# A change to a kernel

A Trainium2 kernel in Tile for eight cores. Each change is traced through the code before it is run; then its result is given, and at the end why.

## The inputs

From the reference program:

~~~python
kernel_name = 'mk_xattn_ffn_d1_seqx_r8_72af74'
~~~

The reference program's inputs, by name, type and shape, before any split over the cores:

~~~text
x: bfloat16 [4, 512, 128]
ctx_1024: bfloat16 [4, 77, 128]
L0_xattn_Wq: bfloat16 [128, 128]
L0_xattn_Wk: bfloat16 [128, 128]
L0_xattn_Wv: bfloat16 [128, 128]
L0_xattn_gru_wih: bfloat16 [384, 128]
L0_xattn_gru_whh: bfloat16 [384, 128]
L0_xattn_gru_bih: bfloat16 [384]
L0_xattn_gru_bhh: bfloat16 [384]
L0_xattn_slot_norm_w: bfloat16 [128]
L0_xattn_input_norm_w: bfloat16 [128]
L0_ffn_Wg: bfloat16 [128, 8]
L0_ffn_Wu: bfloat16 [8, 128, 256]
L0_ffn_Wd: bfloat16 [8, 256, 128]
L0_ffn_W1: bfloat16 [128, 256]
L0_ffn_W2: bfloat16 [256, 128]
~~~

## The kernel

This version passes the check below.

~~~python
import concourse.bass as bass
import concourse.tile as tile
from concourse import mybir
from concourse.libnrt import (
    PhysicalAddress,
    get_dma_mask_from_physical,
    logical_to_physical_core_id,
)
from concourse.masks import make_identity
F32 = mybir.dt.float32
BF = mybir.dt.bfloat16
ALU = mybir.AluOpType
ACTF = mybir.ActivationFunctionType
AX = mybir.AxisListType
ENG = mybir.EngineType
P = 128
D = 128
M = 77
H = 256
E = 8
SCALE = D ** -0.5
EPS_HI, EPS_LO = 9.98377799987793e-07, 1.622538547962904e-09
LN_SCALE = -0.5 * 4.852030263919617
LN_SET = "natural_log_exp_and_others"
TANH_SET = "exp_and_others"
GELU_SET = "gelu_and_others"
def input_shard_spec():
    return {
        "x": (("core_a", "core_b"), "hbm", None),
        "ctx_1024": (("core_a", "core_b"), None, None),
    }
def route(arm, rank, n, skew=False):
    base = arm.logical - arm.logical % 8
    dst = logical_to_physical_core_id(base + rank, arm.node_id_4, trn_type="TRN2")
    mask = get_dma_mask_from_physical(int(arm) % 128, dst)
    got = [e for e in range(16) if mask >> e & 1]
    got = got[-n:] if skew else got[:n]
    assert len(got) == n
    return PhysicalAddress.from_phys(dst).pnc, sum(1 << e for e in got)
def kernel(tc: tile.TileContext, ins: dict, outs: list) -> None:
    nc = tc.nc
    ins = {k: v[:] for k, v in ins.items()}
    x = ins["x"]
    ctx = ins["ctx_1024"]
    out = outs[0][:]
    V, S, G, T = nc.vector, nc.scalar, nc.gpsimd, nc.tensor
    from contextlib import ExitStack
    es = ExitStack()
    with es:
        es.enter_context(tc.manual_schedule(engines={ENG.PE, ENG.Activation, ENG.DVE, ENG.SP}))
        cst = es.enter_context(tc.sbuf_pool(name="cst", bufs=1))
        wk = es.enter_context(tc.sbuf_pool(name="wk", bufs=2))
        xt = cst.tile([P, 2, D], BF, name="xt")
        ctx_sb = cst.tile([M, D], BF, name="ctx_sb")
        wk_ = cst.tile([P, D], BF, name="wk_")
        wq_ = cst.tile([P, D], BF, name="wq_")
        wv_ = cst.tile([P, D], BF, name="wv_")
        wih = cst.tile([P, 3, D], BF, name="wih")
        whh = cst.tile([P, 3, D], BF, name="whh")
        brow = cst.tile([2, 3, D], BF, name="brow")
        bhn = cst.tile([P, 1], BF, name="bhn")
        wn0 = cst.tile([P, 1], BF, name="wn0")
        wn1 = cst.tile([P, 1], BF, name="wn1")
        wg = cst.tile([P, E], BF, name="wg")
        wu = cst.tile([P, E + 1, 2 * D], BF, name="wu")
        wd = cst.tile([P, E + 1, 2, D], BF, name="wd")
        nc.sync.dma_start(out=xt[:], in_=x[0].rearrange("(t p) d -> p t d", t=2))
        S.dma_start(out=wq_[:], in_=ins["L0_xattn_Wq"])
        nc.sync.dma_start(out=wk_[:], in_=ins["L0_xattn_Wk"])
        nc.sync.dma_start(out=wn1[:], in_=ins["L0_xattn_input_norm_w"].rearrange("(d o) -> d o", o=1))
        S.dma_start(out=ctx_sb[:], in_=ctx[0])
        nc.sync.dma_start(out=wn0[:], in_=ins["L0_xattn_slot_norm_w"].rearrange("(d o) -> d o", o=1))
        nc.sync.dma_start(out=wih[:], in_=ins["L0_xattn_gru_wih"].rearrange("(c p) d -> p c d", p=P))
        nc.sync.dma_start(out=wv_[:], in_=ins["L0_xattn_Wv"])
        nc.sync.dma_start(out=whh[:], in_=ins["L0_xattn_gru_whh"].rearrange("(c p) d -> p c d", p=P))
        nc.sync.dma_start(out=brow[0:1], in_=ins["L0_xattn_gru_bih"].rearrange("(o c d) -> o c d", o=1, c=3))
        nc.sync.dma_start(out=brow[1:2], in_=ins["L0_xattn_gru_bhh"].rearrange("(o c d) -> o c d", o=1, c=3))
        nc.sync.dma_start(out=bhn[:], in_=ins["L0_xattn_gru_bhh"][2 * D : 3 * D].rearrange("(d o) -> d o", o=1))
        nc.sync.dma_start(out=wg[:], in_=ins["L0_ffn_Wg"])
        def load_ffn():
            V.memset(wu[:, 0, 0:2], 0.0)
            nc.sync.dma_start(out=wu[:, 0:E], in_=ins["L0_ffn_Wu"].rearrange("e d f -> d e f"))
            nc.sync.dma_start(out=wu[:, E], in_=ins["L0_ffn_W1"])
            nc.sync.dma_start(out=wd[:, 0:E], in_=ins["L0_ffn_Wd"].rearrange("e (p c) d -> p e c d", c=2))
            nc.sync.dma_start(out=wd[:, E], in_=ins["L0_ffn_W2"].rearrange("(p c) d -> p c d", c=2))
        S.preload_act_table_set(LN_SET)
        idb = cst.tile([P, P], BF, name="idb")
        make_identity(nc, idb[:])
        every = cst.tile([64, 8, 2, 2, D], BF, name="every")
        ones = cst.tile([P, P], BF, name="ones")
        V.memset(ones[:], 1.0)
        rcv = cst.tile([M, 6], F32, name="rcv")
        V.memset(rcv[:], 0.0)
        e1 = cst.tile([P, 2], F32, name="e1")
        V.memset(e1[:, 0:1], 1e-11)
        V.memset(e1[:, 1:2], 1e-5)
        eps6 = cst.tile([P, 1], F32, name="eps6")
        V.memset(eps6[:], 1e-6)
        lns = cst.tile([M, 1], F32, name="lns")
        V.memset(lns[:], LN_SCALE)
        invd = cst.tile([P, P], BF, name="invd")
        V.memset(invd[:], 1.0 / D)
        half = cst.tile([2, H], BF, name="half")
        V.memset(half[:], 0.5)
        onr = cst.tile([2, H], BF, name="onr")
        V.memset(onr[:], 1.0)
        cmat = cst.tile([P, P], BF, name="cmat")
        nhalf = cst.tile([P, 2], F32, name="nhalf")
        V.memset(nhalf[:], -0.5)
        epsr = cst.tile([1, P], F32, name="epsr")
        V.memset(epsr[:], 1.0)
        epl = cst.tile([2, M], BF, name="epl")
        V.memset(epl[:], EPS_LO)
        V.memset(epl[0:1], EPS_HI)
        eps2 = cst.tile([1, 2], F32, name="eps2")
        V.memset(eps2[:], 1e-6)
        snd = cst.tile([M, 6], F32, name="snd")
        G.tensor_copy(every[0:1, 0, 0, 0, 0:1], idb[0:1, 0:1])
        G.memset(every[:].rearrange("q r t u d -> q (r t u d)").bitcast(F32), 0.0)
        cc = es.enter_context(
            tc.collective(replica_groups=[list(range(8))], shared_outs=[rcv[:], every[:]], sems=8)
        )
        def swap(k):
            n = 2
            for arm in tc.SwitchCoreId([ENG.Pool], n=512):
                pnc, mask = route(arm, (arm.logical % 8) ^ 1, n)
                cc.remote_dma(
                    rcv[:, k : k + 1], snd[:, k : k + 1], remote_sem=cc.sems[k],
                    pid=pnc, routing_id=arm.pa.rid, dma_engine_mask=mask,
                )
            cc.wait_inc(cc.sems[k], n, acquire=[rcv[:, k : k + 1]])
        gmat = cst.tile([P, M], BF, name="gmat")
        vw = cst.tile([M, 3 * D], BF, name="vw")
        whT = cst.tile([P, 3, D], BF, name="whT")
        wiT = cst.tile([P, 3, D], BF, name="wiT")
        bm = cst.tile([P, 3 * D], BF, name="bm")
        h16 = cst.tile([P, H], BF, name="h16")
        hhf = cst.tile([P, H], BF, name="hhf")
        xT = cst.tile([P, H], BF, name="xT")
        zh = cst.tile([P, H], BF, name="zh")
        p16 = cst.tile([P, H], BF, name="p16")
        rsc = cst.tile([M, 1], F32, name="rsc")
        rss = cst.tile([M, 1], F32, name="rss")
        ctxs = cst.tile([M, D], BF, name="ctxs")
        ctxT2 = cst.tile([P, M], BF, name="ctxT2")
        wgf = cst.tile([P, E], F32, name="wgf")
        bhh_n = cst.tile([P, 1], F32, name="bhh_n")
        sl = [slice(t * P, (t + 1) * P) for t in range(2)]
        def reorder(dst, src):
            V.tensor_copy(
                dst[:].rearrange("p (t u q) -> p t u q", t=2, u=2),
                src[:].rearrange("p (t q u) -> p t u q", t=2, u=2),
            )
        ps1_cm = tc.psum_pool(name="ps1", bufs=1)
        ps1 = ps1_cm.__enter__()
        def bank(tag, shape, dt=F32):
            return ps1.tile(shape, dt, name="ps_" + tag, tag=tag)
        wide = ones[:].rearrange("p (o d) -> p o d", o=1).broadcast_to([P, 4, P])
        def warm(n):
            for _ in range(n):
                T.matmul(idle[:], ones[:], wide, start=True, stop=True)
        idle = bank("c", [P, 4, P])
        warm(6)
        ap = bank("r1", [P, D])
        T.matmul(ap[:], wk_[:], wq_[:], start=True, stop=True)
        st = cst.tile([P, 2, 6], F32, name="st")
        ag = cst.tile([P, 2, 2], F32, name="ag")
        for t in range(2):
            V.bn_stats(st[:, t], xt[:, t])
        for t in range(2):
            V.bn_aggr(ag[:, t], st[:, t])
        lva = cst.tile([P, 2, 2], F32, name="lva")
        vr = cst.tile([P, 2, 2], F32, name="vr")
        S.activation(lva[:, 0], ag[:, :, 1], ACTF.Ln, scale=1.0 + 1e-6, bias=e1[:, 0:1])
        S.activation(vr[:, 0], lva[:, 0], ACTF.Exp, scale=-0.5)
        aT = cst.tile([P, D], BF, name="aT")
        V.tensor_copy(aT[:], ap[:])
        wn1f = cst.tile([P, 1], F32, name="wn1f")
        V.tensor_copy(wn1f[:], wn1[:])
        ctp = bank("r0", [P, M], BF)
        T.transpose(ctp[:], ctx_sb[:], idb[0:M, 0:M])
        warm(1)
        ctxT = cst.tile([P, M], BF, name="ctxT")
        S.activation(ctxT[:], ctp[:], ACTF.Copy, scale=wn1f[:])
        gp = bank("x0", [P, M])
        T.matmul(gp[:], aT[:], ctxT[:], start=True, stop=True)
        sn = cst.tile([P, 2, D], BF, name="sn")
        snT = cst.tile([P, H], BF, name="snT")
        snp = bank("x1", [P, H], BF)
        for t in range(2):
            V.tensor_scalar(sn[:, t], xt[:, t], ag[:, t, 0:1], vr[:, 0, t : t + 1], ALU.subtract, ALU.mult)
            T.transpose(snp[:, sl[t]], sn[:, t], idb[:])
        warm(1)
        V.tensor_scalar(gmat[:], gp[:], wn0[:], None, ALU.mult)
        reorder(snT, snp)
        wTp = bank("z", [P, 3, D], BF)
        for c in range(3):
            T.transpose(wTp[:, c], wih[:, c], idb[:])
        sraw = bank("s", [M, H])
        T.matmul(sraw[:], gmat[:], snT[:], start=True, stop=True)
        warm(1)
        h0 = cst.tile([P, 2, D], BF, name="h0")
        hp = bank("b", [P, H], BF)
        junk = wk.tile([M, D], F32, name="junk")
        cms = wk.tile([M, 1], F32, name="cms")
        lrc = wk.tile([M, 1], F32, name="lrc")
        S.activation(lva[:, 1], ag[:, :, 1], ACTF.Ln, bias=e1[:, 1:2])
        S.activation(vr[:, 1], lva[:, 1], ACTF.Exp, scale=-0.5)
        S.activation(junk[:], ctx_sb[:], ACTF.Square, accum_out=cms[:])
        S.activation(lrc[:], cms[:], ACTF.Ln, scale=1.0 / D, bias=eps6[0:M])
        S.activation(rss[:], lrc[:], ACTF.Exp, scale=-0.5, bias=lns[:])
        S.activation(wiT[:, 0:2], wTp[:, 0:2], ACTF.Copy, scale=0.5)
        S.copy(wiT[:, 2], wTp[:, 2])
        S.activation(rsc[:], lrc[:], ACTF.Exp, scale=-0.5)
        for t in range(2):
            V.tensor_scalar(h0[:, t], xt[:, t], ag[:, t, 0:1], vr[:, 1, t : t + 1], ALU.subtract, ALU.mult)
        bp = bank("r1", [P, 3 * D])
        T.matmul(bp[:], wv_[:], wiT[:].rearrange("p c d -> p (c d)"), start=True, stop=True)
        S.copy(bm[:], bp[:])
        for it in range(3):
            last = it == 2
            km, kz = 2 * it, 2 * it + 1
            nmx = snd[:, km : km + 1]
            zz = snd[:, kz : kz + 1]
            ee = wk.tile([M, H], BF, name="ee")
            if it == 0:
                nm0 = wk.tile([M, 1], F32, name="nm0")
                V.tensor_reduce(nm0[:], sraw[:], AX.X, ALU.max, negate=True)
                V.tensor_scalar(nmx, nm0[:], rss[:], None, ALU.mult)
                S.activation(ee[:], sraw[:], ACTF.Exp, bias=nmx, scale=rss[:], accum_out=zz)
            else:
                lms = wk.tile([M, H], F32, name="lms")
                rsb = wk.tile([M, H], F32, name="rsb")
                S.activation(lms[:], msb[:], ACTF.Ln)
                S.activation(rsb[:], lms[:], ACTF.Exp, scale=-0.5)
                ssn = wk.tile([M, H], F32, name="ssn")
                mx = wk.tile([M, 1], F32, name="mx")
                V.tensor_tensor_reduce(ssn[:], sraw[:], rsb[:], 1.0, -3.0e38, ALU.mult, ALU.max, mx[:])
                V.tensor_scalar(nmx, mx[:], -1.0, None, ALU.mult)
                S.activation(ee[:], ssn[:], ACTF.Exp, bias=nmx, accum_out=zz)
            swap(km)
            if it == 0:
                for t in range(2):
                    T.transpose(hp[:, sl[t]], h0[:, t], idb[:])
                wTp2 = bank("x0", [P, 3, D], BF)
                for c in range(3):
                    T.transpose(wTp2[:, c], whh[:, c], idb[:])
                vp = bank("r0", [M, 3 * D])
                T.matmul(vp[:], ctxT[:], bm[:], start=True, stop=True)
                reorder(h16, hp)
                V.tensor_scalar(whT[:], wTp2[:], 0.5, None, ALU.mult)
                V.tensor_scalar(bhh_n[:], bhn[:], 0.5, None, ALU.mult)
                S.activation(vw[:], vp[:], ACTF.Copy, scale=rsc[:])
                V.tensor_scalar(ctxs[:], ctx_sb[:], rss[:], None, ALU.mult)
            zhp = bank("z", [P, 2, H])
            zp, hnp = zhp[:, 0], zhp[:, 1]
            T.matmul(hnp, whT[:, 2], h16[:], start=True, stop=True)
            T.matmul(zp, brow[:, 1], half[:], start=True, stop=True, skip_group_check=True)
            T.matmul(zp, whT[:, 1], h16[:], start=False, stop=True, skip_group_check=True)
            if it == 0:
                ctp2 = bank("b", [P, M], BF)
                T.transpose(ctp2[:], ctxs[:], idb[0:M, 0:M])
            if it == 1:
                xp = bank("b", [P, H], BF)
                for t in range(2):
                    T.transpose(xp[:, sl[t]], xt[:, t], idb[:])
            xps = [bank("x0", [P, P]), bank("x1", [P, P])]
            for t in range(2):
                T.matmul(xps[t][:], brow[0:1, 2], onr[0:1, 0:P], start=True, stop=True)
            rps = [bank("r0", [P, P])]
            T.matmul(rps[0][:], brow[:, 0], half[:, 0:P], start=True, stop=False)
            T.matmul(rps[0][:], whT[:, 0], h16[:, sl[0]], start=False, stop=True)
            dm = wk.tile([M, 1], F32, name="dm")
            ff = wk.tile([M, 1], F32, name="ff")
            V.tensor_scalar(dm[:], nmx, rcv[:, km : km + 1], 80.0, ALU.subtract, ALU.min)
            S.activation(ff[:], dm[:], ACTF.Exp)
            swap(kz)
            V.tensor_scalar(hhf[:], h16[:], 0.5, None, ALU.mult)
            hns = wk.tile([P, H], F32, name="hns")
            V.tensor_scalar(hns[:], hnp, bhh_n[:], None, ALU.add)
            if it == 0:
                V.tensor_scalar(ctxT2[:], ctp2[:], wn1f[:], None, ALU.mult)
            if it == 1:
                reorder(xT, xp)
            S.preload_act_table_set(TANH_SET)
            rps.append(bank("r1", [P, P]))
            T.matmul(rps[1][:], brow[:, 0], half[:, 0:P], start=True, stop=False)
            T.matmul(rps[1][:], whT[:, 0], h16[:, sl[1]], start=False, stop=True)
            warm(1 if it == 0 else 4)
            if it == 0:
                load_ffn()
            zt = wk.tile([M, 1], F32, name="zt")
            V.scalar_tensor_tensor(zt[:], rcv[:, kz : kz + 1], ff[:], zz, ALU.mult, ALU.add)
            w16 = wk.tile([M, 1], BF, name="w16")
            with nc.allow_low_precision(reason="matmul operand"):
                V.reciprocal(w16[:], zt[:])
            rpb = bank("b", [P, 2 * P])
            rp = rpb[:, 0:2]
            T.matmul(rp, epsr[:], eps2[:], start=True, stop=True)
            for t in range(2):
                T.matmul(rp[:, t : t + 1], ee[:, sl[t]], w16[:], start=False, stop=True, skip_group_check=True)
            warm(2)
            vwz = wk.tile([M, 3 * D], BF, name="vwz")
            V.tensor_scalar(vwz[:], vw[:], w16[:], None, ALU.mult)
            rr = wk.tile([P, 2], BF, name="rr")
            with nc.allow_low_precision(reason="matmul operand"):
                V.reciprocal(rr[:], rp)
            rrb = [rpb[0:M, P : 2 * P], bank("s", [M, P])[:]]
            for t in range(2):
                T.matmul(rrb[t], rr[:, t : t + 1].broadcast_to([P, M]), idb[:], start=True, stop=True, skip_group_check=True)
            warm(1)
            pp = wk.tile([M, H], BF, name="pp")
            tr = wk.tile([P, H], F32, name="tr")
            t1 = wk.tile([P, H], BF, name="t1")
            nn = wk.tile([P, H], BF, name="nn")
            tz = wk.tile([P, H], BF, name="tz")
            for t in range(2):
                V.tensor_tensor(pp[:, sl[t]], ee[:, sl[t]], rrb[t], ALU.mult)
                T.matmul(rps[t][:], vwz[:, 0:D], pp[:, sl[t]], start=False, stop=True, skip_group_check=True)
                T.matmul(xps[t][:], vwz[:, 2 * D : 3 * D], pp[:, sl[t]], start=False, stop=True, skip_group_check=True)
            T.matmul(zp, vwz[:, D : 2 * D], pp[:], start=False, stop=True, skip_group_check=True)
            if last:
                warm(1)
            else:
                msb = bank("b", [M, H])
                T.matmul(msb[:], epl[:], onr[:], start=True, stop=True, skip_group_check=True)
            for t in range(2):
                S.activation(tr[:, sl[t]], rps[t][:], ACTF.Tanh)
                V.scalar_tensor_tensor(t1[:, sl[t]], tr[:, sl[t]], 1.0, hns[:, sl[t]], ALU.add, ALU.mult)
                T.matmul(xps[t][:], idb[:], t1[:, sl[t]], start=False, stop=True, skip_group_check=True)
            if it == 0:
                gp2 = bank("r0", [P, M])
                T.matmul(gp2[:], aT[:], ctxT2[:], start=True, stop=True)
            warm(2 if last else 4)
            S.activation(tz[:], zp, ACTF.Tanh)
            for t in range(2):
                S.activation(nn[:, sl[t]], xps[t][:], ACTF.Tanh)
            zc = wk.tile([P, H], BF, name="zc")
            V.tensor_scalar(zc[:], tz[:], -0.5, 0.5, ALU.mult, ALU.add)
            V.scalar_tensor_tensor(zh[:], tz[:], 1.0, hhf[:], ALU.add, ALU.mult)
            if not last:
                S.preload_act_table_set(LN_SET)
                sq = wk.tile([P, H], BF, name="sq")
                sraw = bank("s", [M, H])
                V.tensor_tensor(p16[:, sl[0]], nn[:, sl[0]], zc[:, sl[0]], ALU.mult)
                V.tensor_tensor(p16[:, sl[1]], nn[:, sl[1]], zc[:, sl[1]], ALU.mult)
                for t in range(2):
                    V.tensor_tensor(h16[:, sl[t]], p16[:, sl[t]], zh[:, sl[t]], ALU.add)
                for t in range(2):
                    V.tensor_tensor(sq[:, sl[t]], h16[:, sl[t]], h16[:, sl[t]], ALU.mult)
                    T.matmul(msb[:, sl[t]], invd[:, 0:M], sq[:, sl[t]], start=False, stop=True, skip_group_check=True)
                if it == 0:
                    V.tensor_scalar(gmat[:], gp2[:], wn0[:], None, ALU.mult)
                T.matmul(sraw[:], gmat[:], h16[:], start=True, stop=True)
                if it == 0:
                    V.tensor_scalar(cmat[:], idb[:], 1.0 / D, None, ALU.subtract)
                    V.tensor_copy(wgf[:], wg[:])
        y16 = cst.tile([P, 2, D], BF, name="y16")
        xh16 = cst.tile([P, H], BF, name="xh16")
        x2f = cst.tile([P, H], F32, name="x2f")
        sq2 = cst.tile([P, H], BF, name="sq2")
        vs2 = cst.tile([P, 2], F32, name="vs2")
        rs2 = cst.tile([P, 2], F32, name="rs2")
        rs16 = cst.tile([P, 2], BF, name="rs16")
        cw = cst.tile([P, 2, E], F32, name="cw")
        x2c = [bank("r0", [P, P]), bank("r1", [P, P])]
        for t in range(2):
            T.matmul(x2c[t][:], cmat[:], xT[:, sl[t]], start=True, stop=False)
            T.matmul(x2c[t][:], cmat[:], zh[:, sl[t]], start=False, stop=False)
        for t in range(2):
            V.tensor_tensor(p16[:, sl[t]], nn[:, sl[t]], zc[:, sl[t]], ALU.mult)
            T.matmul(x2c[t][:], cmat[:], p16[:, sl[t]], start=False, stop=True)
        warm(2)
        vv = [bank("s", [P, 1]), bank("z", [P, 1])]
        for t in range(2):
            S.activation(sq2[:, sl[t]], x2c[t][:], ACTF.Square)
            T.matmul(vv[t][:], sq2[:, sl[t]], invd[:, 0:1], start=True, stop=True)
        S.preload_act_table_set(GELU_SET)
        V.tensor_copy(x2f[:, sl[0]], x2c[0][:])
        for t in range(2):
            V.tensor_scalar(vs2[:, t : t + 1], vv[t][:], 1e-5, None, ALU.add)
            G.tensor_tensor(rs2[:, t : t + 1], vs2[:, t : t + 1], nhalf[:, 0:1], ALU.pow)
            if t == 0:
                V.tensor_copy(x2f[:, sl[1]], x2c[1][:])
        lg = [bank("b", [P, E]), bank("z", [P, E])]
        m8 = cst.tile([P, 2, 8], F32, name="m8")
        ms = cst.tile([P, 2], F32, name="ms")
        nb = cst.tile([P, 2], F32, name="nb")
        th = cst.tile([P, 2, E], F32, name="th")
        mk = cst.tile([P, 2, E], F32, name="mk")
        rb2 = [bank("x0", [P, P]), bank("x1", [P, P])]
        T.matmul(lg[0][:], x2f[:, sl[0]], wgf[:], start=True, stop=True)
        warm(1)
        T.matmul(lg[1][:], x2f[:, sl[1]], wgf[:], start=True, stop=True)
        warm(1)
        def top2(t):
            V.max(m8[:, t], lg[t][:])
            V.tensor_scalar(ms[:, t : t + 1], m8[:, t, 0:1], m8[:, t, 1:2], -0.5, ALU.add, ALU.mult)
        def scale(t):
            V.tensor_copy(rs16[:, t : t + 1], rs2[:, t : t + 1])
            T.matmul(rb2[t][:], rs16[:, t : t + 1].broadcast_to([P, P]), idb[:], start=True, stop=True)
        def bias(t):
            V.tensor_tensor(nb[:, t : t + 1], ms[:, t : t + 1], rs2[:, t : t + 1], ALU.mult)
        def norm(t):
            V.tensor_tensor(xh16[:, sl[t]], x2f[:, sl[t]], rb2[t][:], ALU.mult)
        def gate(t, src):
            S.activation(th[:, t], src, ACTF.Tanh, bias=nb[:, t : t + 1], scale=rs2[:, t : t + 1])
        def mask(t, src):
            V.tensor_scalar(mk[:, t], src, m8[:, t, 1:2], 0.5, ALU.is_ge, ALU.mult)
        def weigh(t):
            V.scalar_tensor_tensor(cw[:, t], th[:, t], 1.0, mk[:, t], ALU.add, ALU.mult)
        top2(0)
        scale(0)
        bias(0)
        gate(0, lg[0][:])
        top2(1)
        scale(1)
        norm(0)
        bias(1)
        gate(1, lg[1][:])
        norm(1)
        hl = cst.tile([P, H], BF, name="hl")
        res = cst.tile([P, H], BF, name="res")
        V.tensor_tensor(hl[:], p16[:], zh[:], ALU.add)
        V.tensor_tensor(res[:], hl[:], xT[:], ALU.add)
        for t in range(2):
            mask(t, lg[t][:])
        ps1_cm.__exit__(None, None, None)
        groups = [
            [(0, E)], [(0, 0), (0, 1)], [(0, 2), (0, 3)], [(0, 4), (0, 5)], [(0, 6), (0, 7)],
            [(1, E), (1, 0)], [(1, 1), (1, 2)], [(1, 3), (1, 4)], [(1, 5), (1, 6)], [(1, 7)],
        ]
        with (
            tc.psum_pool(name="ps4", bufs=3, reuse_waits="tile") as ps4,
            tc.psum_pool(name="ps5", bufs=5, reuse_waits="tile") as ps5,
        ):
            accs = [[None, None], [None, None]]
            pairs = ((0, 0), (0, 2))
            extra = [None]
            ges = {}
            def up(g):
                n = len(groups[g])
                hp = ps4.tile([P, 4, P], F32, name="hpre")
                for i, (t, e) in enumerate(groups[g]):
                    for c in range(2):
                        T.matmul(hp[:, 2 * i + c], wu[:, e, c::2], xh16[:, sl[t]], start=True, stop=True)
                ge = wk.tile([P, 4, P], BF, name="ge", bufs=4)
                S.activation(ge[:, 0 : 2 * n], hp[:, 0 : 2 * n], ACTF.Gelu)
                ges[g] = ge
            def sum_tile():
                return wk.tile([P, D], F32, name="acc", bufs=24)
            def down(g):
                paired = groups[g][0] in pairs
                if paired:
                    y2 = ps5.tile([P, 2, D], F32, name="yp")
                for i, (t, e) in enumerate(groups[g]):
                    yp = y2[:, i] if paired else ps5.tile([P, D], F32, name="yp")[:]
                    for c in range(2):
                        T.matmul(yp, ges[g][:, 2 * i + c], wd[:, e, c], start=c == 0, stop=e != E and c == 1)
                    if e == E:
                        T.matmul(yp, res[:, sl[t]], idb[:], start=False, stop=True)
                    if paired:
                        continue
                    if e == E:
                        accs[t][0] = sum_tile()[:]
                        V.tensor_copy(accs[t][0], yp)
                        continue
                    k = (t + e) % 2 if (t, e) != (1, 0) else 1
                    src, dst = accs[t][k], sum_tile()
                    accs[t][k] = dst[:]
                    if src is None:
                        V.tensor_scalar(dst[:], yp, cw[:, t, e : e + 1], None, ALU.mult)
                    else:
                        V.scalar_tensor_tensor(dst[:], yp, cw[:, t, e : e + 1], src, ALU.mult, ALU.add)
                if paired:
                    t, e = groups[g][0]
                    wy = wk.tile([P, 2, D], F32, name="wy")
                    V.tensor_tensor(
                        wy[:], y2[:],
                        cw[:, t, e : e + 2].rearrange("p (e o) -> p e o", o=1).broadcast_to([P, 2, D]), ALU.mult,
                    )
                    if extra[0] is None:
                        extra[0] = sum_tile()
                        G.tensor_tensor(extra[0][:], wy[:, 0], wy[:, 1], ALU.add)
                    else:
                        pool_add(wy[:, 0])
                        pool_add(wy[:, 1])
            def pool_add(term):
                new = sum_tile()
                G.tensor_tensor(new[:], extra[0][:], term, ALU.add)
                extra[0] = new
            def finish(t):
                if t == 0:
                    pool_add(accs[0][1])
                    G.tensor_tensor(y16[:, 0], extra[0][:], accs[0][0], ALU.add)
                else:
                    V.tensor_tensor(y16[:, 1], accs[1][0], accs[1][1], ALU.add)
                for arm in tc.SwitchCoreId([ENG.Pool], n=512):
                    me = arm.logical % 8
                    pnc, mask = route(arm, 0, 8, skew=me % 2 == 1)
                    for u in range(2):
                        cc.remote_dma(
                            every[:, me, t, u], y16[u * 64 : u * 64 + 64, t],
                            remote_sem=cc.sems[6 + t],
                            pid=pnc, routing_id=arm.pa.rid, dma_engine_mask=mask,
                        )
                    if me == 0 and t == 1:
                        for k in range(2):
                            cc.wait_inc(cc.sems[6 + k], 128, acquire=[every[:, :, k]])
                if t == 1:
                    od = out.rearrange("b (h t q u) d -> q (b h) t (u d)", h=2, t=2, u=2)
                    for k in range(2):
                        nc.sync.dma_start(out=od[:, :, k], in_=every[:, :, k].rearrange("q r u d -> q r (u d)"))
            up(0)
            up(1)
            for t in range(2):
                weigh(t)
            for g in range(len(groups)):
                if g + 2 < len(groups):
                    up(g + 2)
                down(g)
                if g == 5:
                    finish(0)
            finish(1)
~~~

## The check

Each version is built for the chip and then run in the instruction-level simulator with its race detector on. The run must end, and the outputs must be finite and agree with the reference within bounds. A version can fail by a data race, a semaphore race, a deadlock, NaN or inf, wrong values, a read of memory that it has not written, or a refusal by the build. The simulator fills memory that was never written with NaN and refuses most reads of bytes that still belong to an earlier tile. Tile gives a tile its slot at its first write; tiles of one tag take their slots in the order in which the code first writes them, while other ready work may be reordered; a deadlock over slots is found when the kernel is built. The race detector takes semaphore waits and drains, with what follows from them, as order. Queue order serves between TensorE's matmuls and transposes, except in the row-tile case below; on another engine it does not order a compute instruction's write after an earlier compute instruction's read, whatever the distance. It also counts as data races, when nothing orders them, two engines on one PSUM bank and 32-partition quadrant, reads included; two matmuls from different row tiles of one tiling mode into one bank and quadrant; and two Pool instructions in which different Q7 cores both read or both write the same 16 partitions, the cores being counted from each operand's start partition. A wait on an engine's compute instruction covers its earlier compute instructions. Most reads of SBUF or PSUM bytes last written under another tensor's name are refused, padding included.

## Change 1, to the kernel above

~~~diff
--- before.py
+++ after.py
@@ -216,7 +216,6 @@
             V.tensor_scalar(h0[:, t], xt[:, t], ag[:, t, 0:1], vr[:, 1, t : t + 1], ALU.subtract, ALU.mult)
         bp = bank("r1", [P, 3 * D])
         T.matmul(bp[:], wv_[:], wiT[:].rearrange("p c d -> p (c d)"), start=True, stop=True)
-        S.copy(bm[:], bp[:])
         for it in range(3):
             last = it == 2
             km, kz = 2 * it, 2 * it + 1
@@ -227,6 +226,7 @@
                 nm0 = wk.tile([M, 1], F32, name="nm0")
                 V.tensor_reduce(nm0[:], sraw[:], AX.X, ALU.max, negate=True)
                 V.tensor_scalar(nmx, nm0[:], rss[:], None, ALU.mult)
+                V.tensor_copy(bm[:], bp[:])
                 S.activation(ee[:], sraw[:], ACTF.Exp, bias=nmx, scale=rss[:], accum_out=zz)
             else:
                 lms = wk.tile([M, H], F32, name="lms")
@@ -257,13 +257,6 @@
             T.matmul(hnp, whT[:, 2], h16[:], start=True, stop=True)
             T.matmul(zp, brow[:, 1], half[:], start=True, stop=True, skip_group_check=True)
             T.matmul(zp, whT[:, 1], h16[:], start=False, stop=True, skip_group_check=True)
-            if it == 0:
-                ctp2 = bank("b", [P, M], BF)
-                T.transpose(ctp2[:], ctxs[:], idb[0:M, 0:M])
-            if it == 1:
-                xp = bank("b", [P, H], BF)
-                for t in range(2):
-                    T.transpose(xp[:, sl[t]], xt[:, t], idb[:])
             xps = [bank("x0", [P, P]), bank("x1", [P, P])]
             for t in range(2):
                 T.matmul(xps[t][:], brow[0:1, 2], onr[0:1, 0:P], start=True, stop=True)
@@ -277,11 +270,8 @@
             swap(kz)
             V.tensor_scalar(hhf[:], h16[:], 0.5, None, ALU.mult)
             hns = wk.tile([P, H], F32, name="hns")
-            V.tensor_scalar(hns[:], hnp, bhh_n[:], None, ALU.add)
-            if it == 0:
-                V.tensor_scalar(ctxT2[:], ctp2[:], wn1f[:], None, ALU.mult)
-            if it == 1:
-                reorder(xT, xp)
+            if it > 0:
+                V.tensor_scalar(hns[:], hnp, bhh_n[:], None, ALU.add)
             S.preload_act_table_set(TANH_SET)
             rps.append(bank("r1", [P, P]))
             T.matmul(rps[1][:], brow[:, 0], half[:, 0:P], start=True, stop=False)
@@ -299,12 +289,15 @@
             T.matmul(rp, epsr[:], eps2[:], start=True, stop=True)
             for t in range(2):
                 T.matmul(rp[:, t : t + 1], ee[:, sl[t]], w16[:], start=False, stop=True, skip_group_check=True)
-            warm(2)
+            warm(1)
             vwz = wk.tile([M, 3 * D], BF, name="vwz")
-            V.tensor_scalar(vwz[:], vw[:], w16[:], None, ALU.mult)
+            if it > 0:
+                V.tensor_scalar(vwz[:], vw[:], w16[:], None, ALU.mult)
             rr = wk.tile([P, 2], BF, name="rr")
             with nc.allow_low_precision(reason="matmul operand"):
                 V.reciprocal(rr[:], rp)
+            if it == 0:
+                V.tensor_scalar(vwz[:], vw[:], w16[:], None, ALU.mult)
             rrb = [rpb[0:M, P : 2 * P], bank("s", [M, P])[:]]
             for t in range(2):
                 T.matmul(rrb[t], rr[:, t : t + 1].broadcast_to([P, M]), idb[:], start=True, stop=True, skip_group_check=True)
@@ -319,6 +312,8 @@
                 T.matmul(rps[t][:], vwz[:, 0:D], pp[:, sl[t]], start=False, stop=True, skip_group_check=True)
                 T.matmul(xps[t][:], vwz[:, 2 * D : 3 * D], pp[:, sl[t]], start=False, stop=True, skip_group_check=True)
             T.matmul(zp, vwz[:, D : 2 * D], pp[:], start=False, stop=True, skip_group_check=True)
+            if it == 0:
+                V.tensor_scalar(hns[:], hnp, bhh_n[:], None, ALU.add)
             if last:
                 warm(1)
             else:
@@ -329,8 +324,16 @@
                 V.scalar_tensor_tensor(t1[:, sl[t]], tr[:, sl[t]], 1.0, hns[:, sl[t]], ALU.add, ALU.mult)
                 T.matmul(xps[t][:], idb[:], t1[:, sl[t]], start=False, stop=True, skip_group_check=True)
             if it == 0:
+                ctp2 = bank("r1", [P, M], BF)
+                T.transpose(ctp2[:], ctxs[:], idb[0:M, 0:M])
+                V.tensor_scalar(ctxT2[:], ctp2[:], wn1f[:], None, ALU.mult)
+                warm(1)
                 gp2 = bank("r0", [P, M])
                 T.matmul(gp2[:], aT[:], ctxT2[:], start=True, stop=True)
+            if it == 1:
+                xp = bank("r0", [P, H], BF)
+                for t in range(2):
+                    T.transpose(xp[:, sl[t]], xt[:, t], idb[:])
             warm(2 if last else 4)
             S.activation(tz[:], zp, ACTF.Tanh)
             for t in range(2):
@@ -352,6 +355,8 @@
                 if it == 0:
                     V.tensor_scalar(gmat[:], gp2[:], wn0[:], None, ALU.mult)
                 T.matmul(sraw[:], gmat[:], h16[:], start=True, stop=True)
+                if it == 1:
+                    reorder(xT, xp)
                 if it == 0:
                     V.tensor_scalar(cmat[:], idb[:], 1.0 / D, None, ALU.subtract)
                     V.tensor_copy(wgf[:], wg[:])
~~~

### Trace

1. Hunks in diff order.
- `S.copy(bm[:], bp[:])` goes.
- `V.tensor_copy(bm[:], bp[:])` arrives in trip 0 after `nmx`; it reads bank r1 and writes SBUF `bm`.
- The `ctp2` and `xp` transposes into tag b go.
- The early `hns` stays only for trips 1 and 2; the early `ctxT2` and `reorder(xT, xp)` go.
- `warm(2)` becomes `warm(1)` after the `rp` matmuls; in trip 0 `vwz` follows `rr`.
- In trip 0 `hns` follows the `zp` matmul with `pp` (bank z).
- `ctp2` now takes tag r1, then `ctxT2` and `warm(1)`; in trip 1 `xp` takes tag r0.
- `reorder(xT, xp)` closes trip 1.
- No semaphore or remote DMA is edited.

2. `bm`. `bp` is [128, 384] fp32, 1536 B, one bank, tag r1. VectorE may read fp32 from PSUM and write bf16 to SBUF. Could VectorE block in a cycle here? The copy waits for PE's `bp`, which waits for `wv_` and `wiT`. `wiT` is written by `S.activation(wiT[:, 0:2]...)` and `S.copy(wiT[:, 2]...)`, both earlier on ScalarE than `ee`, and both fed by `wTp`, transposed before `sraw`. The `nmx` before the copy needs `rss`, also earlier on ScalarE than `ee`. Nothing here needs a VectorE result issued after the copy. The reader `T.matmul(vp[:], ctxT[:], bm[:]...)` comes later in code, so its dependence is on this copy. The removed ScalarE copy took away only a ScalarE wait on PE, and `ee` still waits for `nmx`.

3. Tag b. The order of tiles was hp, ctp2, rpb, msb, xp, rpb, msb, rpb, lg[0]. It is now hp, rpb, msb, rpb, msb, rpb, lg[0].
- Trip 0: the first write of `rpb` waits for hp's reader, `reorder(h16, hp)`, early on VectorE.
- Trip 1: `rpb` waits for `S.activation(lms[:], msb[:], ACTF.Ln)` at the head of that trip, which precedes everything that needs `rpb`.
- Trip 2 is the same, then `lg[0]` waits for the readers of the last `rpb`.
No slot waits for a later instruction of its own queue.

4. Tag r1. Order: ap, bp, rps[1] trip 0, ctp2, rps[1] trip 1, rps[1] trip 2, x2c[1].
- rps[1] in trip 0 waits for the `bm` copy, which precedes `swap(km)`'s followers on VectorE.
- ctp2 needs rps[1] finished: its last reader is `S.activation(tr[:, sl[1]], rps[1][:]...)`, before it in code. PE has by then passed the `xps[1]` matmul on `t1`, which itself waited for that tanh.
- rps[1] in trip 1 waits for `ctxT2`, in trip 0 on VectorE.

5. Contents of ctp2. `ctxs` is [77, 128], written in trip 0 by `V.tensor_scalar(ctxs[:], ctx_sb[:], rss[:]...)`; the transpose gives [128, 77] bf16, 154 B. The Trainium skill's PSUM page says a 2-byte transpose works in 4-byte words and zeroes the half-word after an odd count. Does that hit anything? Bytes 154 to 155 lie in the same padded 2 KiB bank, with no other live tile in it, and `ctxT2` reads 77 columns only. Harmless. `wn1f` was written in the preamble.

6. Chain to `gp2`. VectorE order in trip 0: t1 for t=0, t1 for t=1, `ctxT2`, `zc`, `zh`. PE order: `xps` matmuls, ctp2 transpose, `warm(1)`, `gp2`. `ctxT2` needs only the transpose; `gp2` needs `ctxT2` and r0 free, where rps[0] was last read by the first `tr` activation. The chain runs forward. `gmat` then reads `gp2` before trip 1's rps[0] takes r0. The first `sraw` has long since read the old `gmat`, and the new `gmat` precedes its `sraw` matmul as before.

7. Tag r0 in trip 1. xp is [128, 256] bf16, 512 B, two transposes of 128 columns. It waits for rps[0]'s tanh. Trip 2's rps[0] matmul waits for `reorder(xT, xp)`, which is the last VectorE work of trip 1. Could that reorder need trip 2's PE? It needs xp only, issued on PE before trip 1's `warm(4)`. Trip 2's VectorE work starts after it. Closed. `xT` is first read by `T.matmul(x2c[t][:], cmat[:], xT...)` after trip 2, so it is written under its own name before any read.

8. `vwz` in trip 0. It reads `vw` and `w16`, both set earlier, and its first reader is the rps matmul with `vwz[:, 0:D]` after `pp`. The VectorE order is w16, rr, vwz, pp. `rr` still reads `rp` before `rrb[0]`, whose start clears the bank's bits, since that matmul uses `rr`.

9. `hns` moved in trip 0. `zhp` is [128, 2, 256] fp32, exactly 2048 B: zp columns 0 to 255, hnp 256 to 511. Does the last zp matmul spoil hnp? It writes 256 columns of zp with `start=False`; the earlier `start=True` on zp clears bits and leaves data, as the skill's PSUM page states. So hnp holds its value. `t1` is the first reader of `hns` and follows it on VectorE. PE: zp matmul, then `xps` with `t1`, so the wait for `hns` runs forward.

10. New pair in bank z: VectorE reads hnp while ScalarE's `S.activation(tz[:], zp, ACTF.Tanh)` may read zp. Formerly `hns` was ordered before the zp matmul and so before `tz`. Now no data path links `hns` to `tz`, and ScalarE queue order after the two `tr` activations proves nothing. Two readers of one bank and quadrant count as a collision. Is there an order? Both are accesses to the same tile `zhp`, through its views; the builder's bank tracking serialises any same-bank pair of two engines within a tensor, reads included in "any". `tz` comes later in code, so it gets a wait on `hns`. `hns` against the zp matmul before it is covered likewise. ScalarE then waits on VectorE's `hns`, which needs only PE's zp matmul and its VectorE predecessors, none of which wait for `tz`. Closed as race and as cycle.

11. Remaining places. `warm(1)` writes only `idle`, tag c, read by nobody. `hns` keeps its two slots in wk and one write per trip, in all three trips. The swaps use `snd` and `rcv` columns untouched here. Values are the same arithmetic; `bm` is rounded to bf16 by another engine.

12. Weighing. No slot order closes on itself, every moved value is written before its first read, and operands are legal. The riskiest new access is `hns` reading hnp beside `tz` reading zp, closed by both being views of one `zhp` tile. The forecast is that the version passes.

Verdict before the run: it passes the check (chance of passing: 88 in 100).

### Result

The version passed the check.

## Why change 1 passed

A near version deadlocked:

~~~text
concourse.bass_interp.DeadlockException: Deadlock detected!
Tile ps_b_1332 (needed by I-1333, InstMatmult from kernel.py::292) is waiting for a slot of tag 'b' of pool 'ps1' (bufs=1); all of that tag's slots are held by ps_b_789.
If the tiles on a line above must be live at the same time, raise bufs= for their tag or give some of them another tag.
Core 0, ins I-1334, InstMatmult from kernel.py::294 deadlocked waiting for instruction I-1333, InstMatmult from kernel.py::292 to start in instruction I-1334
Core 0, ins I-1335, InstMatmult from kernel.py::294 deadlocked waiting for instruction I-1333, InstMatmult from kernel.py::292 to start in instruction I-1335
[cut]
~~~

From that version to this one:

~~~diff
--- before.py
+++ after.py
@@ -258,7 +258,4 @@
             T.matmul(zp, brow[:, 1], half[:], start=True, stop=True, skip_group_check=True)
             T.matmul(zp, whT[:, 1], h16[:], start=False, stop=True, skip_group_check=True)
-            if it == 0:
-                ctp2 = bank("b", [P, M], BF)
-                T.transpose(ctp2[:], ctxs[:], idb[0:M, 0:M])
             xps = [bank("x0", [P, P]), bank("x1", [P, P])]
             for t in range(2):
@@ -318,5 +315,4 @@
             if it == 0:
                 V.tensor_scalar(hns[:], hnp, bhh_n[:], None, ALU.add)
-                V.tensor_scalar(ctxT2[:], ctp2[:], wn1f[:], None, ALU.mult)
             if last:
                 warm(1)
@@ -329,4 +325,8 @@
                 T.matmul(xps[t][:], idb[:], t1[:, sl[t]], start=False, stop=True, skip_group_check=True)
             if it == 0:
+                ctp2 = bank("r1", [P, M], BF)
+                T.transpose(ctp2[:], ctxs[:], idb[0:M, 0:M])
+                V.tensor_scalar(ctxT2[:], ctp2[:], wn1f[:], None, ALU.mult)
+                warm(1)
                 gp2 = bank("r0", [P, M])
                 T.matmul(gp2[:], aT[:], ctxT2[:], start=True, stop=True)
~~~

The place where it could most easily have broken is the slot of the transposed context, `ctp2`. Each tag of `ps1` has one slot (`bufs=1`), so a new tile waits until the readers of the old one are done.

In the near version `ctp2 = bank("b", [P, M], BF)` was written before `rpb`, also tag b, while its only reader, the `ctxT2` operation, stood after the `pp` loop. VectorE's `rr` and `pp` precede that reader and need `rpb`, so the `epsr` matmul into `rpb` waited for a reader queued behind its own consumers. The message says that the matmul of line 292 needs a tile of tag 'b' whose slot is held by `ps_b_789`. By the hunk headers the `epsr` matmul is line 289 of this version, and the near version has three more lines above it, so line 292 is that matmul and the waiting tile is `rpb`. The tile before it in tag b in trip 0 is `ctp2`; in the later trips it is `msb`, which is read at the head of the trip. Tile found this cycle while building, so no program resulted.

In this version `ctp2 = bank("r1", [P, M], BF)` is written after the `xps` matmuls. The previous r1 tile, `rps[1]`, was last read by the `tr` Tanh, which those matmuls already followed through `t1`. `ctxT2` comes next and frees r1 long before trip 1's `rps[1]`. Tag b in trip 0 now runs `hp`, `rpb`, `msb`.

The kernel before the change also used tag b, but read `ctp2` before `zt`, ahead of everything that needs `rpb`. The rule comes from the code and the message.

The trace in hindsight. The forecast was right. Steps 3 and 4 decided it: step 3 recounts tag b without `ctp2`, and step 4 shows that r1's earlier reader comes before the transpose and that `ctxT2` frees the slot for trip 1. The recounts hold: 1536 B for `bp`, 154 B for `ctp2`, 512 B for `xp`, 2048 B for `zhp`. Step 10 leans on the builder's same-bank tracking within one tensor for `hns` beside `tz`; the pass settles that doubt for the race detector, not for the chip. Step 5's half-word after an odd count stays a skill-page matter, harmless since only 77 columns are read.

To carry over. When a PSUM tile of a one-slot tag or its reader is moved, list the tag's tiles in write order and check that each tile's last reader is queued ahead of any operation that needs the next tile.
